# A change to a kernel

A Trainium2 kernel in Tile for eight cores. Each change is traced through the code before it is run; then its result is given, and at the end why.

## The inputs

From the reference program:

~~~python
kernel_name = 'mk_conv_preact_d2_conv_nhwc768_r4_8c146f'
_drawn_inputs = setup_float32
def setup_float32(seed: int=0):
    np.random.seed(seed)
    _w = jnp.asarray
    def _rec_inputs():
        import jax
        import jax.numpy as jnp
        _gk = jax.random.key(0)
        x = -0.0001538 + 1 * jax.random.normal(jax.random.fold_in(_gk, 1), (8, 32, 32, 192), jnp.float32)
        return x
    x = _rec_inputs()
    def _L0_conv_setup():
        import jax, jax.numpy as jnp
        import numpy as np
        DIM = 192
        NUM_HEADS = 12
        key = jax.random.key(0)
        k1, k2, k3 = jax.random.split(key, 3)
        x = jax.random.normal(k1, (8, 32, 32, DIM), dtype=jnp.float32)
        lim_qkv = float(np.sqrt(6.0 / (DIM + 3 * DIM)))
        lim_o = float(np.sqrt(6.0 / (DIM + DIM)))
        w_qkv = jax.random.uniform(k2, (DIM, 3 * DIM), jnp.float32, -lim_qkv, lim_qkv)
        w_o = jax.random.uniform(k3, (DIM, DIM), jnp.float32, -lim_o, lim_o)
        return {'x': x, 'w_qkv': w_qkv, 'w_o': w_o}
    _L0_conv_all = _L0_conv_setup()
    _L0_conv_in = {k: v for k, v in _L0_conv_all.items() if k in ('w_qkv', 'w_o')}
    del _L0_conv_all
    def _L1_conv_setup():
        import jax, jax.numpy as jnp
        import numpy as np
        DIM = 192
        NUM_BLOCKS = 4
        BLOCK = DIM // NUM_BLOCKS
        SCALE = 0.02
        def _block_mul(t, w):
            return jnp.einsum('...bd,bdk->...bk', t, w)
        key = jax.random.key(0)
        ks = jax.random.split(key, 7)
        x = jax.random.normal(ks[0], (8, 16, 16, DIM), dtype=jnp.float32)
        w1 = SCALE * jax.random.normal(ks[1], (2, NUM_BLOCKS, BLOCK, BLOCK), dtype=jnp.float32)
        b1 = SCALE * jax.random.normal(ks[2], (2, NUM_BLOCKS, BLOCK), dtype=jnp.float32)
        w2 = SCALE * jax.random.normal(ks[3], (2, NUM_BLOCKS, BLOCK, BLOCK), dtype=jnp.float32)
        b2 = SCALE * jax.random.normal(ks[4], (2, NUM_BLOCKS, BLOCK), dtype=jnp.float32)
        lim = 1.0 / np.sqrt(DIM)
        bias_w = jax.random.uniform(ks[5], (DIM, DIM), minval=-lim, maxval=lim, dtype=jnp.float32)
        bias_b = jax.random.uniform(ks[6], (DIM,), minval=-lim, maxval=lim, dtype=jnp.float32)
        return {'x': x, 'w1': w1, 'b1': b1, 'w2': w2, 'b2': b2, 'bias_w': bias_w, 'bias_b': bias_b}
    _L1_conv_all = _L1_conv_setup()
    _L1_conv_in = {k: v for k, v in _L1_conv_all.items() if k in ('w1', 'b1', 'w2', 'b2', 'bias_w', 'bias_b')}
    del _L1_conv_all
    return {'x': x, 'L0_conv_w_qkv': _L0_conv_in['w_qkv'], 'L0_conv_w_o': _L0_conv_in['w_o'], 'L1_conv_w1': _L1_conv_in['w1'], 'L1_conv_b1': _L1_conv_in['b1'], 'L1_conv_w2': _L1_conv_in['w2'], 'L1_conv_b2': _L1_conv_in['b2'], 'L1_conv_bias_w': _L1_conv_in['bias_w'], 'L1_conv_bias_b': _L1_conv_in['bias_b']}
def setup_float32(seed=0):
    import zlib
    import numpy as np
    out = dict(_drawn_inputs(seed))
    spreads = {}
    factors = {'L1_conv_w1': 3.392, 'L1_conv_b1': 8.0, 'L1_conv_w2': 2.739}
    for name, (base, spread) in spreads.items():
        noise = np.random.default_rng([zlib.crc32(name.encode()), seed]).standard_normal(out[name].shape)
        drawn = base * np.exp(spread * noise) if base else spread * noise
        out[name] = jnp.asarray(drawn.astype(out[name].dtype))
    for name, factor in factors.items():
        out[name] = (out[name] * factor).astype(out[name].dtype)
    return out
def setup_inputs():
    return {k: jnp.asarray(v).astype(jnp.bfloat16) for k, v in setup_float32(0).items()}
~~~

## The kernel

This version passes the check below.

~~~python
from collections import deque
import contextlib
import ml_dtypes
import numpy as np
import concourse.bass as bass
import concourse.tile as tile
from concourse import mybir
from concourse.libnrt import PhysicalAddress, get_dma_mask_from_physical, logical_to_physical_core_id
BF = mybir.dt.bfloat16
F32 = mybir.dt.float32
U32 = mybir.dt.uint32
ACT = mybir.ActivationFunctionType
ALU = mybir.AluOpType
RG = [list(range(8))]
PIECES = [(0, 0, 0, 64), (0, 0, 64, 128), (0, 1, 0, 128), (1, 0, 0, 128), (1, 1, 0, 64), (1, 1, 64, 128)]
SAFE = 240.0
def input_shard_spec():
    return {"x": (("core_a", "core_b", "hbm"), None, None, None)}
def _consts():
    p = np.arange(128)[:, None]
    a = np.arange(4)[None, :]
    tok = p * 4 + a
    h, w = tok // 32, tok % 32
    ke = np.arange(272)
    kh = np.concatenate([2 * (ke // 17), 2 * (ke // 17) + 1])
    kw = np.concatenate([ke % 17, ke % 17])
    th = 2 * np.pi * ((h[:, :, None] * kh + w[:, :, None] * kw) % 32) / 32.0
    fwd = np.concatenate([np.cos(th), -np.sin(th)], axis=2) / 32.0
    c = np.where((kw == 0) | (kw == 16), 1.0, 2.0) / 32.0
    thi = th.transpose(2, 1, 0).reshape(544, 512)
    ire = c[:, None] * np.cos(thi)
    iim = -c[:, None] * np.sin(thi)
    inv = np.zeros((128, 10, 512))
    for par in range(2):
        o = 272 * par
        for j in range(2):
            inv[:, 4 * par + j] = ire[o + j * 128:o + (j + 1) * 128]
            inv[:, 4 * par + 2 + j] = iim[o + j * 128:o + (j + 1) * 128]
        inv[64 * par:64 * par + 16, 8 + par] = ire[o + 256:o + 272]
        inv[64 * par + 32:64 * par + 48, 8 + par] = iim[o + 256:o + 272]
    bf = ml_dtypes.bfloat16
    g = np.kron(np.eye(16), np.ones((6, 6)) / 6144.0).astype(np.float32)
    blk = np.zeros((128, 6), np.float32)
    blk[:, 0:4] = np.kron(np.eye(4), np.ones((32, 1)))
    blk[0, 4] = blk[32, 4] = blk[64, 5] = blk[96, 5] = 1 / 6144.0
    return fwd.astype(bf), inv.astype(bf), g, blk
def kernel(tc, ins, outs):
    nc = tc.nc
    x = ins["x"]
    out = outs[0]
    fwd_np, inv_np, g_np, blk_np = _consts()
    fwd_d = nc.inline_tensor(fwd_np, name="c_fwd")
    inv_d = nc.inline_tensor(inv_np, name="c_inv")
    g_d = nc.inline_tensor(g_np, name="c_g")
    blk_d = nc.inline_tensor(blk_np, name="c_blk")
    V, S, P, T = nc.vector, nc.scalar, nc.gpsimd, nc.tensor
    W, NCH = 256, 4
    with contextlib.ExitStack() as es:
        es.enter_context(tc.manual_schedule(engines={mybir.EngineType.PE, mybir.EngineType.SP}))
        cst = es.enter_context(tc.sbuf_pool(name="cst", bufs=1))
        ppool = es.enter_context(tc.sbuf_pool(name="pp", bufs=12))
        wk = es.enter_context(tc.sbuf_pool(name="wk", bufs=2))
        dq = es.enter_context(tc.tile_pool(name="dq", bufs=1, space=bass.MemoryType.DRAM))
        xs = cst.tile([128, 2, 2, 2, 192], BF, name="xs")
        xv = x[:, :, :, :].flatten().rearrange("(s p a c) -> p s a c", s=2, p=128, a=4)
        for h, eng in ((0, nc.sync), (1, nc.scalar)):
            eng.dma_start(out=xs[:, h].rearrange("p s a c -> p s (a c)"), in_=xv[:, :, 2 * h:2 * h + 2].rearrange("p s a c -> p s (a c)"))
        def of_u(t, u):
            return t[:, u // 4, u % 2, (u // 2) % 2, :]
        warm = cst.tile([128, 512], BF, name="warm")
        V.memset(warm[:].bitcast(U32), 0)
        ident = cst.tile([128, 128], BF, name="ident")
        P.memset(ident[:], 1.0)
        P.affine_select(ident[:], ident[:], pattern=[[-1, 128]], compare_op=ALU.is_equal, fill=0.0, base=0, channel_multiplier=1)
        wqkv = cst.tile([96, 2, 576], BF, name="wqkv")
        nc.scalar.dma_start(out=wqkv[:], in_=ins["L0_conv_w_qkv"][:, :].rearrange("(a p) n -> p a n", p=96))
        blk = cst.tile([128, 6], F32, name="blk")
        nc.sync.dma_start(out=blk[:], in_=blk_d[:, :])
        gm = cst.tile([96, 96], F32, name="gm")
        nc.sync.dma_start(out=gm[:], in_=g_d[:, :])
        wo = cst.tile([96, 2, 192], BF, name="wo")
        nc.sync.dma_start(out=wo[:], in_=ins["L0_conv_w_o"][:, :].rearrange("(a p) n -> p a n", p=96))
        bw = cst.tile([96, 2, 192], BF, name="bw")
        nc.sync.dma_start(out=bw[:], in_=ins["L1_conv_bias_w"][:, :].rearrange("(a p) n -> p a n", p=96))
        w1bd = cst.tile([96, 2, 3, 96], BF, name="w1bd")
        w2bd = cst.tile([96, 2, 2, 96], BF, name="w2bd")
        wqp = cst.tile([96, 2, 12, 32], BF, name="wqp")
        wkp = cst.tile([96, 2, 12, 32], BF, name="wkp")
        V.memset(wkp[:].bitcast(U32), 0)
        V.memset(wqp[:].bitcast(U32), 0)
        ones = cst.tile([128, 32], BF, name="ones")
        V.memset(ones[:], 1.0)
        P.memset(w1bd[:].bitcast(U32), 0)
        P.memset(w2bd[:].bitcast(U32), 0)
        for hf in range(2):
            for b in range(2):
                sl = slice(48 * b, 48 * b + 48)
                nc.sync.dma_start(out=w1bd[sl, hf, 0:2, sl], in_=ins["L1_conv_w1"][:, 2 * hf + b, :, :].rearrange("r d k -> d r k"))
                nc.sync.dma_start(out=w2bd[sl, hf, :, sl], in_=ins["L1_conv_w2"][:, 2 * hf + b, :, :].rearrange("r d k -> d r k"))
        b1 = cst.tile([96, 2, 2], BF, name="b1")
        b2c = cst.tile([96, 2, 2], BF, name="b2c")
        for hf in range(2):
            nc.sync.dma_start(out=b1[:, :, hf:hf + 1], in_=ins["L1_conv_b1"][:, 2 * hf:2 * hf + 2, :].rearrange("r b k -> (b k) r").unsqueeze(2))
            nc.sync.dma_start(out=b2c[:, :, hf:hf + 1], in_=ins["L1_conv_b2"][:, 2 * hf:2 * hf + 2, :].rearrange("r b k -> (b k) r").unsqueeze(2))
        brow = cst.tile([97, 2, 2, 96], BF, name="brow")
        nc.sync.dma_start(out=brow[96:97, :, :, :], in_=ins["L1_conv_b2"][:, :, :].rearrange("r (h b) k -> h r (b k)", h=2).unsqueeze(0))
        bbrow = cst.tile([97, 192], BF, name="bbrow")
        nc.sync.dma_start(out=bbrow[96:97, :], in_=ins["L1_conv_bias_b"][:].unsqueeze(0))
        fwd = cst.tile([128, 4, 1088], BF, name="fwd")
        inv = cst.tile([128, 10, 512], BF, name="inv")
        for t in range(0, 4, 2):
            nc.sync.dma_start(out=fwd[:, t:t + 2, :], in_=fwd_d[:, t:t + 2, :])
        nc.sync.dma_start(out=inv[:], in_=inv_d[:, :, :])
        pid = nc.sync.partition_id()
        for hf in range(2):
            P.tensor_copy(wkp[:, hf, :, 0:16], wqkv[:, hf, 192:384].rearrange("p (h d) -> p h d", h=12))
        for hf in range(2):
            P.tensor_copy(wqp[:, hf, :, 0:16], wqkv[:, hf, 0:192].rearrange("p (h d) -> p h d", h=12))
        vaug = cst.tile([128, 8, 12, 17], BF, name="vaug")
        V.memset(vaug[:, :, :, 16:17], 1.0)
        mhalf = cst.tile([96, 2], F32, name="mhalf")
        P.memset(mhalf[:], -0.5)
        xT = cst.tile([96, 2, 1024], BF, name="xT")
        xn = cst.tile([96, 2, 1024], BF, name="xn")
        qT = cst.tile([128, 3, 1024], BF, name="qT")
        kT = cst.tile([128, 3, 1024], BF, name="kT")
        ats = [cst.tile([128, 2, 192], BF, name=f"at{c}") for c in range(NCH)]
        x1 = cst.tile([128, 8, 192], BF, name="x1")
        x1T = cst.tile([97, 2, 1024], BF, name="x1T")
        r1 = cst.tile([97, 2, 560], BF, name="r1")
        i1 = cst.tile([96, 2, 560], BF, name="i1")
        sums = cst.tile([96, 2, 2, NCH], F32, name="sums")
        def rstd_from(mean, ex2, name):
            var = wk.tile([96, 2], F32, name=f"var{name}", bufs=1)
            for hf in range(2):
                V.scalar_tensor_tensor(var[:, hf:hf + 1], mean[:, hf:hf + 1], mean[:, hf:hf + 1], ex2[:, hf:hf + 1], ALU.mult, ALU.subtract, reverse1=True)
            anchor["var"] = V.tensor_scalar(var[:], var[:], 0.0, 1e-5, ALU.max, ALU.add)
            rs = wk.tile([96, 2], F32, name=f"rs{name}", bufs=1)
            anchor["pow"] = P.tensor_tensor(rs[:], var[:], mhalf[:], ALU.pow)
            return rs
        anchor = {}
        def later(ins, name):
            tc.add_manual_dep(ins.ins, anchor[name].ins.name, mybir.DependencyInfo(mybir.DependencyClass.NoSync, mybir.DependencyReason.SCHED_ONLY))
        def qk_proj(dst, wp, g, c0, c1, ps, eng):
            n = c1 - c0
            for hf in range(2):
                T.matmul(ps[:, 0:n], wp[:, hf, 4 * g:4 * g + 4, :].rearrange("p h d -> p (h d)"), xn[:, hf, c0:c1], start=hf == 0, stop=hf == 1)
            if eng == 0:
                V.tensor_copy(dst[:, g, c0:c1], ps[:, 0:n])
            else:
                S.copy(dst[:, g, c0:c1], ps[:, 0:n])
        with tc.psum_pool(name="ps0", bufs=1) as ps0:
            tcols = (0, 256, 512, 1024)
            xTp = [ps0.tile([96, 2, tcols[i + 1] - tcols[i]], BF, name=f"xTp{i}") for i in range(3)]
            xsq = wk.tile([128, 2, 2, 2, 192], BF, name="xsq", bufs=1)
            for h in range(2):
                V.tensor_tensor(xsq[:, h], xs[:, h], xs[:, h], ALU.mult)
            sp = ps0.tile([128, 192], F32, name="sp")
            def col_sums(k, h):
                for a in range(2):
                    for s in range(2):
                        q = 2 * k + s
                        T.matmul(sp[32 * q:32 * q + 32, :], ones[:], (xs, xsq)[k][:, h, s, a, :], start=(h, a) == (0, 0), stop=(h, a) == (1, 1), tile_position=(0, 32 * q), skip_group_check=True)
            def tr(u):
                i = min(u // 2, 2)
                o = u * 128 - tcols[i]
                for hf in range(2):
                    T.transpose(xTp[i][:, hf, o:o + 128], of_u(xs, u)[:, hf * 96:(hf + 1) * 96], ident[:])
            col_sums(0, 0)
            tr(0)
            col_sums(0, 1)
            col_sums(1, 0)
            col_sums(1, 1)
            red = wk.tile([128, 32], F32, name="red", bufs=1)
            V.tensor_reduce(red[:], sp[:].rearrange("p (g c) -> p g c", c=6), mybir.AxisListType.X, ALU.add)
            redx = wk.tile([128, 32, 6], F32, name="redx", bufs=1)
            V.tensor_copy(redx[:], red[:].unsqueeze(2).broadcast_to([128, 32, 6]))
            tr(1)
            S.copy(xT[:, :, 0:256], xTp[0][:])
            tr(2)
            tr(3)
            S.copy(xT[:, :, 256:512], xTp[1][:])
            gp = ps0.tile([96, 2, 2], F32, name="gp")
            for hf in range(2):
                T.matmul(gp[:, hf, :], redx[:, 16 * hf:16 * hf + 16, :].rearrange("p g c -> p (g c)"), blk[:, 4:6], start=True, stop=True)
            for u in range(4, 8):
                tr(u)
            for hf in range(2):
                S.copy(xT[:, hf, 512:1024], xTp[2][:, hf, :])
            gs1 = wk.tile([96, 2, 2], F32, name="gs1", bufs=1)
            V.tensor_copy(gs1[:], gp[:])
            rs1 = rstd_from(gs1[:, :, 0], gs1[:, :, 1], "1")
            def normalize(c0, c1):
                return [V.tensor_scalar(xn[:, hf, c0:c1], xT[:, hf, c0:c1], gs1[:, hf, 0:1], rs1[:, hf:hf + 1], ALU.subtract, ALU.mult) for hf in range(2)]
            normalize(0, 256)
            wm = ps0.tile([128, 512], F32, name="wm")
            for _ in range(3):
                T.matmul(wm[:], warm[:, 0:128], warm[:], start=True, stop=True)
            kq = [ps0.tile([128, 256], F32, name=f"kq{i}") for i in range(2)]
            for hf in range(2):
                for i, w in enumerate((wkp, wqp)):
                    T.matmul(kq[i][:], w[:, hf, 0:4, :].rearrange("p h d -> p (h d)"), xn[:, hf, 0:256], start=hf == 0, stop=hf == 1)
            anchor["k"] = V.tensor_copy(kT[:, 0, 0:256], kq[0][:])
            S.copy(qT[:, 0, 0:256], kq[1][:])
            for c0, c1 in ((256, 512), (512, 1024)):
                for ins in normalize(c0, c1):
                    later(ins, "k")
        rcv, ys = {}, []
        setup = [P.memset(x1T[96:97, :, :].bitcast(U32), 0x3F803F80), P.memset(r1[0:96, :, 544:560], 0.0),
                 P.memset(r1[96:97, :, :].bitcast(U32), 0x3F803F80), P.memset(i1[:, :, 544:560], 0.0)]
        for h in range(2):
            ys.append(cst.tile([128, 2, 2, 192], BF, name=f"y{h}"))
            for s in range(2):
                rcv[h, s] = cst.tile([128, 7, 2, 192], BF, name=f"rcv{h}{s}")
                setup.append(P.memset(rcv[h, s][:].bitcast(U32), 0))
        for ins in setup:
            later(ins, "pow")
        part = cst.tile([96, 2, 4, 272], F32, name="part")
        pbf = cst.tile([96, 2, 4, 272], BF, name="pbf")
        xf = cst.tile([96, 2, 4, 272], BF, name="xf")
        w2cr = cst.tile([97, 2, 192], BF, name="w2cr")
        w2ci = cst.tile([96, 2, 192], BF, name="w2ci")
        bwT = cst.tile([96, 2, 192], BF, name="bwT")
        b1f = cst.tile([96, 2, 2], F32, name="b1f")
        psA = es.enter_context(tc.psum_pool(name="psA", bufs=1, reuse_waits="tile"))
        psM = es.enter_context(tc.psum_pool(name="psM", bufs=1, reuse_waits="tile"))
        def mbank(k):
            pool, tag = ((psM, "m"), (psA, "av"))[k]
            return pool.tile([128, 512], F32, name="mb", tag=tag)
        def v_proj(tp, k):
            ps = mbank(k)[:, 0:384].rearrange("p (t n) -> p t n", t=2)
            for i in range(2):
                t = 2 * tp + i
                for hf in range(2):
                    T.matmul(ps[:, i, :], xn[:, hf, t * 128:(t + 1) * 128], wqkv[:, hf, 384:576], start=hf == 0, stop=hf == 1)
            V.tensor_copy(vaug[:, 2 * tp:2 * tp + 2, :, 0:16], ps.rearrange("p t (h d) -> p t h d", h=12))
        def setup_w2(hf):
            def run():
                tp = psM.tile([96, 2, 96], BF, name="w2t", tag="m")
                for r in range(2):
                    T.transpose(tp[:, r, :], w2bd[:, hf, r, :], ident[0:96, 0:96])
                w2t = wk.tile([96, 2, 96], BF, name="w2ts", bufs=2)
                V.tensor_copy(w2t[:], tp[:])
                setup_state[hf] = w2t
            def run2():
                w2t = setup_state[hf]
                pp = psM.tile([97, 3, 96], F32, name="w2p", tag="m")
                T.matmul(pp[0:96, 0, :], w2t[:, 0, :], w2bd[:, hf, 1, :], start=True, stop=True)
                T.matmul(pp[0:96, 1, :], w2t[:, 1, :], w2bd[:, hf, 1, :], start=True, stop=True)
                T.matmul(pp[96:97, 2, :], b2c[:, 0, hf:hf + 1], w2bd[:, hf, 1, :], start=True, stop=True)
                later(V.tensor_copy(w2cr[0:96, hf, 0:96], w2bd[:, hf, 0, :]), "mm")
                V.tensor_copy(w2cr[0:96, hf, 96:192], pp[0:96, 0, :])
                later(V.tensor_scalar(w2ci[:, hf, 0:96], w2bd[:, hf, 1, :], -1.0, None, ALU.mult), "mm")
                V.tensor_tensor(w2ci[:, hf, 96:192], w2bd[:, hf, 0, :], pp[0:96, 1, :], ALU.subtract)
                later(V.tensor_copy(w2cr[96:97, hf, 0:96], brow[96:97, hf, 0, :]), "mm")
                V.tensor_tensor(w2cr[96:97, hf, 96:192], pp[96:97, 2, :], brow[96:97, hf, 1, :], ALU.add)
            return [run, run2]
        setup_state = {}
        def setup_misc():
            later(V.tensor_scalar(w1bd[:, :, 2, :], w1bd[:, :, 1, :], -1.0, None, ALU.mult), "mm")
            later(V.tensor_copy(b1f[:], b1[:]), "mm")
            bp = psM.tile([96, 2, 192], BF, name="bwt", tag="m")
            for ci in range(2):
                for oi in range(2):
                    T.transpose(bp[:, ci, oi * 96:(oi + 1) * 96], bw[:, oi, ci * 96:(ci + 1) * 96], ident[0:96, 0:96])
            V.tensor_copy(bwT[:], bp[:])
        order = [(c, g) for c in range(NCH) for g in range(3)]
        qkmax = cst.tile([128, 2, 3, 4], F32, name="qkmax")
        guard = {}
        def guard_abs(i, t, g, h, after):
            ins = V.tensor_reduce(qkmax[:, i, g, h:h + 1], t[:, g, h * 256:(h + 1) * 256], mybir.AxisListType.X, ALU.max, apply_absolute_value=True)
            tc.add_manual_dep(ins.ins, after.ins.name, mybir.DependencyInfo(mybir.DependencyClass.NoSync, mybir.DependencyReason.SCHED_ONLY))
        def guard_flag():
            qk = wk.tile([128, 2, 3], F32, name="qk", bufs=1)
            V.tensor_reduce(qk[:], qkmax[:], mybir.AxisListType.X, ALU.max)
            bnd = wk.tile([128, 3], F32, name="bnd", bufs=1)
            V.tensor_tensor(bnd[:], qk[:, 0, :], qk[:, 1, :], ALU.mult)
            bp = mbank(0)
            for g in range(3):
                T.matmul(bp[0:1, 4 * g:4 * g + 4], bnd[:, g:g + 1], blk[:, 0:4], start=True, stop=True)
            top = wk.tile([1, 1], F32, name="top", bufs=1)
            V.tensor_reduce(top[:], bp[0:1, 0:12], mybir.AxisListType.X, ALU.max)
            flag = wk.tile([1, 1], U32, name="flag", bufs=1)
            V.tensor_scalar(flag[:], top[:], SAFE, None, ALU.is_le)
            guard["safe"] = nc.values_load(flag[0:1, 0:1], min_val=0, max_val=1, skip_runtime_bounds_check_because="a comparison gives 0 or 1")
        banks = [(c, g, kp, j) for c, g in order for kp in range(4) for j in range(4)]
        tiles = [banks[i:i + 3] for i in range(0, len(banks), 3)]
        NT = len(tiles)
        ptiles = {}
        avp = {}
        fills = deque()
        def fill(cost, fn):
            fills.append((cost, fn))
        def post_norm(c, g, av):
            rc = wk.tile([128, 2, 4, 1], F32, name="rc")
            V.reciprocal(rc[:], av[:, :, :, 16:17])
            o = ats[c][:, :, 64 * g:64 * g + 64].rearrange("p q (j d) -> p q j d", j=4)
            V.tensor_tensor(o, av[:, :, :, 0:16], rc[:].broadcast_to([128, 2, 4, 16]), ALU.mult)
        def post_tr(c, at):
            atp = psM.tile([96, 2, W], BF, name="atp", tag="m")
            for hf in range(2):
                for q in range(2):
                    T.transpose(atp[:, hf, q * 128:(q + 1) * 128], at[:, q, hf * 96:(hf + 1) * 96], ident[:])
            aT = wk.tile([96, 2, W], BF, name="aT")
            V.tensor_copy(aT[:], atp[:])
            return aT
        def post_x1(c, aT, q, k=0):
            xp = mbank(k)[:, 0:192]
            for hf in range(2):
                T.matmul(xp, aT[:, hf, q * 128:(q + 1) * 128], wo[:, hf, :], start=hf == 0, stop=hf == 1)
            V.tensor_tensor(x1[:, 2 * c + q, :], xp, of_u(xs, 2 * c + q), ALU.add)
        def post_xeo(c):
            xeo = wk.tile([128, 2, 192], BF, name="xeo")
            V.tensor_tensor(xeo[:, 0, :], x1[:, 2 * c, :], x1[:, 2 * c + 1, :], ALU.add)
            anchor["xeo"] = V.tensor_tensor(xeo[:, 1, :], x1[:, 2 * c, :], x1[:, 2 * c + 1, :], ALU.subtract)
            return xeo
        def post_x1T(c, aT, oh, k=0):
            xtp = mbank(k)[0:96, 0:W]
            for hf in range(2):
                T.matmul(xtp, wo[:, hf, oh * 96:(oh + 1) * 96], aT[:, hf, :], start=hf == 0, stop=hf == 1)
            cs = slice(c * W, (c + 1) * W)
            V.scalar_tensor_tensor(x1T[0:96, oh, cs], xtp, 0.0, xT[:, oh, cs], ALU.add, ALU.add, accum_out=sums[:, oh, 0, c:c + 1])
            sq = wk.tile([96, W], BF, name="sqs")
            V.scalar_tensor_tensor(sq[:], x1T[0:96, oh, cs], 0.0, x1T[0:96, oh, cs], ALU.add, ALU.mult, accum_out=sums[:, oh, 1, c:c + 1])
        def post_dft(cs, xeos, hf, f):
            dp = psM.tile([96, 272], F32, name="dp", tag="m")
            for n, (c, xeo) in enumerate(zip(cs, xeos)):
                T.matmul(dp[:], xeo[:, f % 2, hf * 96:(hf + 1) * 96], fwd[:, c, f * 272:(f + 1) * 272], start=n == 0, stop=n == len(cs) - 1)
            if cs[0] == 0:
                V.tensor_copy(part[:, hf, f, :], dp[:])
            else:
                V.tensor_tensor(pbf[:, hf, f, :], dp[:], part[:, hf, f, :], ALU.add)
        xeos = {}
        def queue_post(c, at):
            st = xeos[c] = {}
            fill(430, lambda: st.update(aT=post_tr(c, at)))
            fill(320, lambda: post_x1(c, st["aT"], 0))
            fill(320, lambda: (post_x1(c, st["aT"], 1), st.update(xeo=post_xeo(c))))
            fill(430, lambda: post_x1T(c, st["aT"], 0))
            fill(430, lambda: post_x1T(c, st["aT"], 1))
            if c == 0:
                return
            cs = (0, 1) if c == 1 else (c,)
            for hf in range(2):
                for f in range(4):
                    fill(230 * len(cs), lambda hf=hf, f=f: post_dft(cs, [xeos[k]["xeo"] for k in cs], hf, f))
        ps_scores = contextlib.ExitStack()
        psS = ps_scores.enter_context(tc.psum_pool(name="psS", bufs=2, reuse_waits="tile"))
        if True:
            def emit_scores(i):
                ps = psS.tile([128, 3, 512], F32, name="sps", tag="s")
                for k in range(2):
                    for b, (c, g, kp, j) in enumerate(tiles[i]):
                        r = slice(32 * j, 32 * j + 16)
                        kt = 2 * kp + k
                        T.matmul(ps[:, b, k * W:(k + 1) * W], kT[r, g, kt * 128:(kt + 1) * 128], qT[r, g, c * W:(c + 1) * W], start=True, stop=True, tile_position=(32 * j, 0))
                pt = ppool.tile([128, 3, 2, W], BF, name="pt", tag="pt")
                S.activation(pt[:].rearrange("p a k w -> p (a k w)"), ps[:].rearrange("p a w -> p (a w)"), ACT.Exp, scale=0.25)
                ptiles[i] = pt
            def emit_av(unit):
                i, b, (c, g, kp, j) = unit
                if (kp, j) == (0, 0):
                    avp[c, g] = mbank(1)[:, 0:136].rearrange("p (q h d) -> p q h d", q=2, h=4)
                for k in range(2):
                    for q in range(2):
                        anchor["mm"] = T.matmul(avp[c, g][:, q, j, :], ptiles[i][:, b, k, q * 128:(q + 1) * 128], vaug[:, 2 * kp + k, 4 * g + j, :],
                                 start=(kp, j, k, q) == (0, 0, 0, 0), stop=(kp, j, k, q) == (3, 3, 1, 1), skip_group_check=True)
                if (kp, j) == (3, 3) and (c, g) != order[-1]:
                    post_norm(c, g, avp[c, g])
                    if g == 2 and c < NCH - 1:
                        queue_post(c, ats[c])
                    return False
                return True
            def safe_attention():
                q_d = dq.tile([12, 8, 16, 128], BF, name="q_d")
                k_d = dq.tile([12, 16, 1024], BF, name="k_d")
                v_d = dq.tile([12, 8, 128, 17], BF, name="v_d")
                a_d = dq.tile([12, 8, 128, 16], BF, name="a_d")
                for h in range(12):
                    r = slice(32 * (h % 4), 32 * (h % 4) + 16)
                    nc.sync.dma_start(out=q_d[h].rearrange("u d t -> d u t"), in_=qT[r, h // 4, :].rearrange("d (u t) -> d u t", u=8))
                    nc.sync.dma_start(out=k_d[h], in_=kT[r, h // 4, :])
                    nc.sync.dma_start(out=v_d[h].rearrange("u t d -> t u d"), in_=vaug[:, :, h, :])
                kh = wk.tile([16, 1024], BF, name="kh", bufs=1)
                vh = wk.tile([128, 8, 17], BF, name="vh", bufs=1)
                qh = wk.tile([16, 128], BF, name="qh", bufs=1)
                with tc.For_i(0, 12) as h:
                    nc.sync.dma_start(out=kh[:], in_=k_d[bass.ds(h, 1)].rearrange("o d t -> (o d) t"))
                    nc.sync.dma_start(out=vh[:], in_=v_d[bass.ds(h, 1)].rearrange("o u t d -> t (o u) d"))
                    with tc.For_i(0, 8) as u:
                        nc.sync.dma_start(out=qh[:], in_=q_d[bass.ds(h, 1), bass.ds(u, 1)].rearrange("o z d t -> (o z d) t"))
                        ps = x1b
                        for k in range(2):
                            T.matmul(ps[k][:], qh[:], kh[:, k * 512:(k + 1) * 512], start=True, stop=True)
                        nmx = wk.tile([128, 1], F32, name="nmx")
                        mx = wk.tile([128, 2], F32, name="mx")
                        for k in range(2):
                            V.tensor_reduce(mx[:, k:k + 1], ps[k][:], mybir.AxisListType.X, ALU.max)
                        V.tensor_reduce(nmx[:], mx[:], mybir.AxisListType.X, ALU.max)
                        V.tensor_scalar(nmx[:], nmx[:], -0.25, None, ALU.mult)
                        pe = wk.tile([128, 1024], BF, name="pe", bufs=1)
                        for k in range(2):
                            S.activation(pe[:, k * 512:(k + 1) * 512], ps[k][:], ACT.Exp, scale=0.25, bias=nmx[:])
                        tp = mbank(0)[:].bitcast(BF)
                        for kt in range(8):
                            T.transpose(tp[:, kt * 128:(kt + 1) * 128], pe[:, kt * 128:(kt + 1) * 128], ident[:])
                        pT = wk.tile([128, 1024], BF, name="pT", bufs=1)
                        V.tensor_copy(pT[:], tp)
                        av = mbank(0)
                        for kt in range(8):
                            T.matmul(av[:, 0:17], pT[:, kt * 128:(kt + 1) * 128], vh[:, kt, :], start=kt == 0, stop=kt == 7)
                        ri = wk.tile([128, 1], F32, name="ri")
                        V.reciprocal(ri[:], av[:, 16:17])
                        oh = wk.tile([128, 16], BF, name="oh")
                        V.tensor_scalar(oh[:], av[:, 0:16], ri[:], None, ALU.mult)
                        nc.sync.dma_start(out=a_d[bass.ds(h, 1), bass.ds(u, 1)].rearrange("o z t d -> (o z t) d"), in_=oh[:])
                for c in range(NCH):
                    for q in range(2):
                        nc.sync.dma_start(out=ats[c][:, q, :].rearrange("t (h d) -> t h d", h=12), in_=a_d[:, 2 * c + q, :, :].rearrange("h t d -> t h d"))
                for c in range(NCH - 1):
                    queue_post(c, ats[c])
                while fills:
                    fills.popleft()[1]()
                c, g = order[-1]
                V.tensor_copy(avp[c, g][:, :, :, 0:16], ats[c][:, :, 64 * g:64 * g + 64].rearrange("p q (j d) -> p q j d", j=4))
                V.memset(avp[c, g][:, :, :, 16:17], 1.0)
                preload(0)
            units = [(kT, wkp, 0, o) for o in (256, 512, 768)] + [(qT, wqp, 1, 0)] + [(kT, wkp, 1, o) for o in (0, 256, 512, 768)]
            units += [None] * 4 + [(qT, wqp, 2, 0)] + [(kT, wkp, 2, o) for o in (0, 256, 512, 768)]
            units += [(qT, wqp, g, o) for o in (256, 512, 768) for g in range(3)]
            units = deque(units)
            n_unit = [0, 0]
            def proj_unit():
                u, k = units.popleft(), n_unit[0] % 2
                n_unit[0] += 1
                if u is None:
                    v_proj(n_unit[1], k)
                    n_unit[1] += 1
                else:
                    d, w, g, o = u
                    qk_proj(d, w, g, o, o + 256, mbank(k), 0)
            fill(430, setup_misc)
            for hf in range(2):
                for fn in setup_w2(hf):
                    fill(250, fn)
            riders = deque((i, t, g, h) for i, t in enumerate((qT, kT)) for g in range(3) for h in range(4))
            avq = deque()
            for i in range(NT):
                emit_scores(i)
                avq.extend((i, b, u) for b, u in enumerate(tiles[i]))
                if units:
                    if i < 2:
                        T.matmul(mbank(1)[:], warm[:, 0:128], warm[:], start=True, stop=True)
                    for _ in range(min(3, len(units))):
                        proj_unit()
                    continue
                ready = sum(t <= i - 2 for t, _, _ in avq)
                cost = fills[0][0] if fills and ready <= 14 else 0
                n = (690 - cost) // 108
                while n > 0 and avq and avq[0][0] <= i - 2:
                    n -= 1
                    if not emit_av(avq.popleft()):
                        break
                if cost:
                    fills.popleft()[1]()
                if i >= 14 and riders:
                    guard_abs(*riders.popleft(), anchor["mm"])
                    if not riders:
                        fills.appendleft((100, guard_flag))
            ps_scores.close()
            psT = es.enter_context(tc.psum_pool(name="psT", bufs=6, reuse_waits="tile"))
            def tbank():
                return psT.tile([128, 512], F32, name="tb", tag="t")
            pieces = [(hf, f) for f in (0, 2, 1, 3) for hf in range(2)]
            dps = {}
            def preload(k):
                hf, f = pieces[k]
                T.matmul(dps[k][0:96, 0:272], ident[0:96, 0:96], pbf[:, hf, f, :], start=True, stop=True)
            while fills:
                fills.popleft()[1]()
            while avq[0][0] < NT - 1:
                emit_av(avq.popleft())
            for k in range(3):
                dps[k] = tbank()
            for _ in range(2):
                T.matmul(dps[0][:], warm[:, 0:128], warm[:], start=True, stop=True)
            preload(0)
            while avq:
                emit_av(avq.popleft())
            c = NCH - 1
            xtb, x1b = tbank(), [tbank(), tbank()]
            with tc.If(guard["safe"] == 0, name="guard"):
                safe_attention()
            for q in range(2):
                T.matmul(x1b[q][:, 0:192], ident[:], of_u(xs, 2 * (NCH - 1) + q), start=True, stop=True)
            post_norm(*order[-1], avp[order[-1]])
        aT = post_tr(c, ats[c])
        dps[3] = mbank(1)
        for k in range(1, 4):
            preload(k)
        cs = slice(c * W, (c + 1) * W)
        for oh in range(2):
            for hf in range(2):
                T.matmul(xtb[0:96, oh * W:(oh + 1) * W], wo[:, hf, oh * 96:(oh + 1) * 96], aT[:, hf, :], start=hf == 0, stop=hf == 1)
        for q in range(2):
            for hf in range(2):
                T.matmul(x1b[q][:, 0:192], aT[:, hf, q * 128:(q + 1) * 128], wo[:, hf, :], start=False, stop=hf == 1, skip_group_check=True)
        for oh in range(2):
            anchor["x1T"] = V.scalar_tensor_tensor(x1T[0:96, oh, cs], xtb[0:96, oh * W:(oh + 1) * W], 0.0, xT[:, oh, cs], ALU.add, ALU.add, accum_out=sums[:, oh, 0, c:c + 1])
        for q in range(2):
            S.copy(x1[:, 2 * c + q, :], x1b[q][:, 0:192])
        xeo = wk.tile([128, 2, 192], BF, name="xeo")
        for par, op in enumerate((ALU.add, ALU.subtract)):
            later(V.tensor_tensor(xeo[:, par, :], x1[:, 2 * c, :], x1[:, 2 * c + 1, :], op), "x1T")
        for oh in range(2):
            sq = wk.tile([96, W], BF, name="sqs")
            anchor["sq"] = S.activation(sq[:], x1T[0:96, oh, cs], ACT.Square, accum_out=sums[:, oh, 1, c:c + 1])
        wmb = mbank(0)
        for _ in range(2):
            T.matmul(wmb[:], warm[:, 0:128], warm[:], start=True, stop=True)
        w1s = cst.tile([96, 2, 3, 96], BF, name="w1s")
        bwTs = cst.tile([97, 2, 192], BF, name="bwTs")
        dc = wk.tile([96, 2, 1], F32, name="dc", bufs=1)
        def dft_last(k):
            hf, f = pieces[k]
            if k not in dps:
                dps[k] = tbank()
                preload(k)
            T.matmul(dps[k][0:96, 0:272], xeo[:, f % 2, hf * 96:(hf + 1) * 96], fwd[:, c, f * 272:(f + 1) * 272], start=False, stop=True, skip_group_check=True)
        def dft_read(k):
            hf, f = pieces[k]
            lo = 1 if f == 0 else 0
            if k in (4, 6, 7):
                later(V.tensor_copy(xf[:, hf, f, lo:], dps[k][0:96, lo:272]), "var")
            else:
                later(S.copy(xf[:, hf, f, lo:], dps[k][0:96, lo:272]), "sq")
            if f == 0:
                V.tensor_copy(dc[:, hf, :], dps[k][0:96, 0:1])
        for k in range(2):
            dft_last(k)
            dft_read(k)
        gp2 = mbank(0)[0:96, 0:16]
        T.matmul(gp2, gm[:], sums[:].rearrange("p a b c -> p (a b c)"), start=True, stop=True)
        gs2 = wk.tile([96, 2, 2], F32, name="gs2", bufs=1)
        V.tensor_reduce(gs2[:].rearrange("p a b -> p (a b)"), gp2.rearrange("p (ab c) -> p ab c", c=NCH), mybir.AxisListType.X, ALU.add)
        rs2 = rstd_from(gs2[:, :, 0], gs2[:, :, 1], "2")
        for k in range(2, 8):
            dft_last(k)
            dft_read(k)
        for hf in range(2):
            V.tensor_scalar(w1s[:, hf, :, :], w1bd[:, hf, :, :], rs2[:, hf:hf + 1], None, ALU.mult)
        later(V.scalar_tensor_tensor(xf[:, :, 0, 0:1], gs2[:, :, 0:1], -32.0, dc[:], ALU.mult, ALU.add), "var")
        mneg = wk.tile([96, 2], BF, name="mneg", bufs=1)
        later(V.tensor_scalar(mneg[:], gs2[:, :, 0:1].rearrange("p a b -> p (a b)"), -1.0, None, ALU.mult), "var")
        for hf in range(2):
            V.tensor_scalar(bwTs[0:96, hf, :], bwT[:, hf, :], rs2[:, hf:hf + 1], None, ALU.mult)
        def mlp1(par, hf):
            fs = slice(272 * par, 272 * par + 272)
            rp = tbank()[0:96, 0:272]
            T.matmul(rp, w1s[:, hf, 0, :], xf[:, hf, par, :], start=True, stop=False)
            T.matmul(rp, w1s[:, hf, 2, :], xf[:, hf, 2 + par, :], start=False, stop=True)
            S.activation(r1[0:96, hf, fs], rp, ACT.Relu, bias=b1f[:, 0, hf:hf + 1])
            ip = tbank()[0:96, 0:272]
            T.matmul(ip, w1s[:, hf, 1, :], xf[:, hf, par, :], start=True, stop=False)
            T.matmul(ip, w1s[:, hf, 0, :], xf[:, hf, 2 + par, :], start=False, stop=True)
            V.tensor_scalar(i1[:, hf, fs], ip, b1f[:, 1, hf:hf + 1], 0.0, ALU.add, ALU.max)
        Y = cst.tile([128, 9, 192], BF, name="Y")
        def mlp2(par, j):
            fs = slice(272 * par + j * 128, 272 * par + (j + 1) * 128)
            yp = tbank()[:, 0:384].rearrange("p (h n) -> p h n", h=2)
            for hf in range(2):
                T.matmul(yp[:, hf, :], r1[:, hf, fs], w2cr[:, hf, :], start=True, stop=False)
                T.matmul(yp[:, hf, :], i1[:, hf, fs], w2ci[:, hf, :], start=False, stop=True)
            ypv = yp.rearrange("p h (r c) -> p h r c", r=2)
            S.copy(Y[:, 4 * par + j, :].rearrange("p (h c) -> p h c", h=2), ypv[:, :, 0, :])
            V.tensor_copy(Y[:, 4 * par + 2 + j, :].rearrange("p (h c) -> p h c", h=2), ypv[:, :, 1, :])
        def mlp2_rest():
            yp = tbank()[:, 0:192].rearrange("p (h c) -> p h c", h=2)
            for par in range(2):
                fs = slice(272 * par + 256, 272 * par + 288)
                for ri in range(2):
                    q = 64 * par + 32 * ri
                    for hf in range(2):
                        T.matmul(yp[q:q + 32, hf, :], r1[:, hf, fs], w2cr[:, hf, 96 * ri:96 * ri + 96], start=True, stop=False, tile_position=(0, q))
                        T.matmul(yp[q:q + 32, hf, :], i1[:, hf, fs], w2ci[:, hf, 96 * ri:96 * ri + 96], start=False, stop=True, tile_position=(0, q))
            S.copy(Y[:, 8, :].rearrange("p (h c) -> p h c", h=2), yp)
        bx = cst.tile([128, 4, 2, 192], F32, name="bx")
        bps = {}
        def residual(a, bank):
            bp = bank[:, 0:384].rearrange("p (s n) -> p s n", s=2)
            for s in range(2):
                T.matmul(bp[:, s, :], ident[:], x1[:, 2 * a + s, :], start=s == 0, stop=False, skip_group_check=True)
            return bp
        def bias_tile(a):
            bp = bps.get(a)
            if bp is None:
                bp = residual(a, tbank())
            for s in range(2):
                ts = slice((2 * a + s) * 128, (2 * a + s + 1) * 128)
                T.matmul(bp[:, s, :], x1T[0:96, 0, ts], bwTs[0:96, 0, :], start=False, stop=False, skip_group_check=True)
                T.matmul(bp[:, s, :], x1T[0:97, 1, ts], bwTs[0:97, 1, :], start=False, stop=s == 1, skip_group_check=True)
            S.copy(bx[:, a, :, :], bp)
        bps[0] = residual(0, mbank(1))
        bps[1] = residual(1, mbank(0))
        mlp1(0, 0)
        mlp1(0, 1)
        rowp = tbank()
        for hf in range(2):
            T.matmul(rowp[96:97, 0:192], mneg[:, hf:hf + 1], bwTs[0:96, hf, :], start=hf == 0, stop=hf == 1)
        V.tensor_tensor(bwTs[96:97, 1, :], rowp[96:97, 0:192], bbrow[96:97, :], ALU.add)
        mlp1(1, 0)
        mlp1(1, 1)
        bias_tile(0)
        mlp2(0, 0)
        mlp2(0, 1)
        mlp2(1, 0)
        mlp2(1, 1)
        mlp2_rest()
        bias_tile(1)
        def inv_tile(a):
            ts = slice(a * 128, (a + 1) * 128)
            ep, op = tbank()[:, 0:192], tbank()[:, 0:192]
            for par, ps in ((0, ep), (1, op)):
                for j in range(4):
                    T.matmul(ps, inv[:, 4 * par + j, ts], Y[:, 4 * par + j, :], start=j == 0, stop=False)
                T.matmul(ps, inv[:, 8 + par, ts], Y[:, 8, :], start=False, stop=True)
            t = wk.tile([128, 2, 192], F32, name="t")
            def finish(s):
                ins = V.tensor_tensor(t[:, s, :], ep, bx[:, a, s, :], ALU.add)
                if s == 1 and a % 2 == 1:
                    later(ins, 0)
                ins = V.tensor_tensor(ys[a // 2][:, s, a % 2, :], t[:, s, :], op, (ALU.add, ALU.subtract)[s])
                if a % 2 == 1:
                    anchor[s] = ins
                return ins
            finish(0)
            return finish
        for a in range(4):
            fin = inv_tile(a)
            if a % 2 == 0:
                fin0 = fin
            else:
                for f in (fin0, fin):
                    later(f(1), 0)
            if 0 < a < 3:
                bias_tile(a + 1)
        ov = out[:, :, :, :].flatten().rearrange("(r s p a c) -> p r s a c", r=8, s=2, p=128, a=4)
        with tc.collective(replica_groups=RG, shared_outs=[r[:] for r in rcv.values()], sems=len(PIECES)) as cc:
            for arm in tc.SwitchCoreId([mybir.EngineType.Pool]):
                rank = arm.logical % 8
                base = arm.logical - rank
                p0 = logical_to_physical_core_id(base, arm.node_id_4)
                if rank:
                    pa = PhysicalAddress.from_phys(p0, node_id=arm.node_id_4)
                    mask = get_dma_mask_from_physical(int(arm) % 128, p0)
                    for i, (h, s, q0, q1) in enumerate(PIECES):
                        cc.remote_dma(rcv[h, s][q0:q1, rank - 1].rearrange("p a c -> p (a c)"), ys[h][q0:q1, s].rearrange("p a c -> p (a c)"),
                                      remote_sem=cc.sems[i], pid=pa.pnc, routing_id=pa.rid, dma_engine_mask=mask)
                else:
                    cc.wait_entry_barrier(synchronizes=[r[:] for r in rcv.values()])
                    tot = sum(bin(get_dma_mask_from_physical(logical_to_physical_core_id(base + r, arm.node_id_4), p0)).count("1") for r in range(1, 8))
                    for i, (h, s, q0, q1) in enumerate(PIECES):
                        cc.wait_inc(cc.sems[i], tot, acquire=[rcv[h, s][q0:q1]])
            def own(h):
                for s in range(2):
                    nc.sync.dma_start(out=ov[:, 0, s, 2 * h:2 * h + 2, :], in_=ys[h][:, s], cond=pid == 0)
            own(0)
            for i, (h, s, q0, q1) in enumerate(PIECES):
                nc.sync.dma_start(out=ov[q0:q1, 1:8, s, 2 * h:2 * h + 2, :], in_=rcv[h, s][q0:q1], cond=pid == 0)
                if i == 1:
                    own(1)
~~~

## The check

Each version is built for the chip and then run in the instruction-level simulator with its race detector on. The run must end, and the outputs must be finite and agree with the reference within bounds. A version can fail by a data race, a semaphore race, a deadlock, NaN or inf, wrong values, a read of memory that it has not written, or a refusal by the build. The simulator fills memory that was never written with NaN and refuses most reads of bytes that still belong to an earlier tile. Tile gives a tile its slot at its first write; tiles of one tag take their slots in the order in which the code first writes them, while other ready work may be reordered; a deadlock over slots is found when the kernel is built.

## Change 1, to the kernel above

~~~diff
--- before.py
+++ after.py
@@ -58,7 +58,7 @@
     with contextlib.ExitStack() as es:
         es.enter_context(tc.manual_schedule(engines={mybir.EngineType.PE, mybir.EngineType.SP}))
         cst = es.enter_context(tc.sbuf_pool(name="cst", bufs=1))
-        ppool = es.enter_context(tc.sbuf_pool(name="pp", bufs=12))
+        ppool = es.enter_context(tc.sbuf_pool(name="pp", bufs=15))
         wk = es.enter_context(tc.sbuf_pool(name="wk", bufs=2))
         dq = es.enter_context(tc.tile_pool(name="dq", bufs=1, space=bass.MemoryType.DRAM))
         xs = cst.tile([128, 2, 2, 2, 192], BF, name="xs")
@@ -193,9 +193,6 @@
             def normalize(c0, c1):
                 return [V.tensor_scalar(xn[:, hf, c0:c1], xT[:, hf, c0:c1], gs1[:, hf, 0:1], rs1[:, hf:hf + 1], ALU.subtract, ALU.mult) for hf in range(2)]
             normalize(0, 256)
-            wm = ps0.tile([128, 512], F32, name="wm")
-            for _ in range(3):
-                T.matmul(wm[:], warm[:, 0:128], warm[:], start=True, stop=True)
             kq = [ps0.tile([128, 256], F32, name=f"kq{i}") for i in range(2)]
             for hf in range(2):
                 for i, w in enumerate((wkp, wqp)):
@@ -425,10 +422,12 @@
                 V.tensor_copy(avp[c, g][:, :, :, 0:16], ats[c][:, :, 64 * g:64 * g + 64].rearrange("p q (j d) -> p q j d", j=4))
                 V.memset(avp[c, g][:, :, :, 16:17], 1.0)
                 preload(0)
-            units = [(kT, wkp, 0, o) for o in (256, 512, 768)] + [(qT, wqp, 1, 0)] + [(kT, wkp, 1, o) for o in (0, 256, 512, 768)]
-            units += [None] * 4 + [(qT, wqp, 2, 0)] + [(kT, wkp, 2, o) for o in (0, 256, 512, 768)]
-            units += [(qT, wqp, g, o) for o in (256, 512, 768) for g in range(3)]
-            units = deque(units)
+            def k_units(g, *blocks):
+                return [(kT, wkp, g, 256 * b) for b in blocks]
+            def q_units(b, *groups):
+                return [(qT, wqp, g, 256 * b) for g in groups]
+            units = deque(k_units(0, 1, 2, 3) + q_units(0, 1) + k_units(1, 0, 1) + [None] + k_units(1, 2, 3) + [None]
+                          + q_units(0, 2) + k_units(2, 0) + [None] + k_units(2, 1) + [None] + k_units(2, 2, 3))
             n_unit = [0, 0]
             def proj_unit():
                 u, k = units.popleft(), n_unit[0] % 2
@@ -439,19 +438,23 @@
                 else:
                     d, w, g, o = u
                     qk_proj(d, w, g, o, o + 256, mbank(k), 0)
+            for b in range(1, NCH):
+                for d, w, g, o in q_units(b, 0, 1, 2):
+                    fill(430, lambda d=d, w=w, g=g, o=o: qk_proj(d, w, g, o, o + 256, mbank(0), 0))
             fill(430, setup_misc)
             for hf in range(2):
                 for fn in setup_w2(hf):
                     fill(250, fn)
             riders = deque((i, t, g, h) for i, t in enumerate((qT, kT)) for g in range(3) for h in range(4))
             avq = deque()
+            room = 200
             for i in range(NT):
                 emit_scores(i)
                 avq.extend((i, b, u) for b, u in enumerate(tiles[i]))
                 if units:
-                    if i < 2:
-                        T.matmul(mbank(1)[:], warm[:, 0:128], warm[:], start=True, stop=True)
-                    for _ in range(min(3, len(units))):
+                    room += 690
+                    while units and room >= (430 if units[0] else 640):
+                        room -= 430 if units[0] else 640
                         proj_unit()
                     continue
                 ready = sum(t <= i - 2 for t, _, _ in avq)
~~~

### Trace

1. The diff, hunk by hunk.
 - `ppool` goes from 12 to 15 bufs; a `pt` tile is 3·2·256·2 = 3072 B per partition, so SBUF grows by 9216 B.
 - The PSUM tile `wm` and its three warm matmuls leave `ps0`.
 - `units` is rebuilt. It keeps the K blocks, the four V entries and Q block 0 of groups 1 and 2. The nine Q units at offsets 256, 512 and 768 are dropped from it.
 - Those nine Q projections become `fill(430, ...)` entries at the head of `fills`, ahead of `setup_misc`, using `mbank(0)`.
 - The loop over `units` is paced by `room` (start 200, plus 690 per trip; 430 per projection, 640 per V unit) instead of three per trip, and the two warm matmuls on `mbank(1)` in trips 0 and 1 go.

2. Space. The large `cst` tiles (`rcv` 21504, `inv` 10240, `fwd` 8704, `part` 8704, `qT` and `kT` 6144 each, `bx` 6144, and the smaller ones) come to about 130 KB. `pp` is now 46080 B and `wk` is roughly 18 KB. The total is near 194 KB. The Trainium skill's SBUF page gives about 208 KiB usable, so this fits with more than 5 KiB to spare.

3. Removing `wm`. Does any line read it? None does. `warm` itself is still written by `V.memset(warm[:].bitcast(U32), 0)` and read by the later warm matmuls. The `mbank(1)` warm tiles had no reader either. No data edge is lost.

4. Run the `units` loop.
 - i=0: room 890, K(0,1) and K(0,2), leaving 30.
 - i=1: 720, K(0,3), leaving 290.
 - i=2: 980, Q block 0 of group 1 and K(1,0), leaving 120.
 - i=3: 810, K(1,1), leaving 380, below 640 for V.
 - i=4: 1070, V and K(1,2), leaving 0.
 - i=5: 690, K(1,3), leaving 260.
 - i=6: 950, V, leaving 310.
 - i=7: 1000, Q block 0 of group 2 and K(2,0), leaving 140.
 - i=8: 830, V, leaving 190.
 - i=9: 880, K(2,1), leaving 450.
 - i=10: 1140, V and K(2,2), leaving 70.
 - i=11: 760, K(2,3), and `units` is empty.
 Trips 0 to 11 all end in `continue`; trip 12 is the first to reach AV work or a fill.

5. Are the operands for chunk 0 written before their scores? Tile i holds banks 3i to 3i+2, and each (c, g) has 16 banks, four per `kp`.
 - Tile 1 (bank 4) needs K(0,1), tile 2 (bank 8) K(0,2): both trip 0.
 - Tile 4 (bank 12) needs K(0,3): trip 1.
 - Tile 5 (bank 16) needs Q group 1 and K(1,0): trip 2.
 - Tile 6 (bank 20) needs K(1,1): trip 3. Tile 8 (bank 24) needs K(1,2): trip 4. Tile 9 (bank 28) needs K(1,3): trip 5.
 - Tile 10 (bank 32) needs Q group 2 and K(2,0): trip 7.
 - Tile 12 (bank 36) needs K(2,1): trip 9. Tile 13 (bank 40) needs K(2,2): trip 10. Tile 14 (bank 44) needs K(2,3): trip 11.
 Every chunk 0 score has its writer in an earlier trip.

6. V units: the counter `n_unit[1]` runs 0 to 3, so all of `vaug` is written by trip 10, before the first `emit_av` in trip 12.

7. `pt` slots. Tile 15 reuses tile 0's slot. Tile 0 is banks 0 to 2, consumed by AV matmuls in trip 12, ahead of the scores of trip 15 in the written PE order. Fifteen tiles are held at trip 14, exactly the pool. No cycle appears here.

8. Chunk 1. Bank 48 is (c=1, g=0), so tile 16 (banks 48 to 50) reads `qT[r, g, c * W:(c + 1) * W]` = `qT[r, 0, 256:512]`. The only line that now writes it is the first fill, `qk_proj(qT, wqp, 0, 256, 512, ...)`. Does that fill run in trips 12 to 15? The gate is `cost = fills[0][0] if fills and ready <= 14 else 0`, where `ready` counts queued AV banks with t <= i - 2. With cost 0, n = 690 // 108 = 6.
 - i=12: tiles 0 to 10 ready, 33; banks 0 to 5 go.
 - i=13: 36 - 6 = 30; banks 6 to 11 go.
 - i=14: 39 - 12 = 27; banks 12 to 15 go, then the break after bank 15.
 - i=15: 42 - 16 = 26; banks 16 to 21 go.
 All four exceed 14, so `if cost:` never pops a fill.

9. Continue until the gate opens. i=16: 45 - 22 = 23, six go. i=17: 48 - 28 = 20, four go (bank 31 breaks). i=18: 51 - 32 = 19, six go. i=19: 54 - 38 = 16, six go. i=20: 57 - 44 = 13, and the first fill finally runs. Its write to `qT[:, 0, 256:512]` thus follows `emit_scores(16)` to `emit_scores(20)` in the code.

10. Could another writer or reordering close this? In `ps0`, `S.copy(qT[:, 0, 0:256], kq[1][:])` covers block 0 only, and the remaining units write block 0 only for groups 1 and 2. No memset of `qT` exists. PE is under `manual_schedule`, so the fill's matmuls stay behind tile 16's. Dependencies follow code order, making the later copy a write after the read. `qT` is a single-buffer `cst` tile whose columns 256 to 512 have no earlier contents.

11. The guard riders read `qT` columns of later blocks too: from trip 14, `guard_abs` takes h=0, then h=1 of group 0 in trip 15, before any such fill. That VectorE reduction over `qT[:, 0, 256:512]` also precedes its writer, so there is a second unwritten read, even one trip sooner in code order.

12. Ranking. The chunk 0 operands, V, slots and space all close. The certain fault on every schedule is the read of `qT[:, 0, 256:512]` by the trip 15 rider and by tile 16's scores before its only writer runs in trip 20. The bytes are NaN-filled, so NaN would follow through Exp, but the root and first event is the read of never-written memory. The forecast is that class.

Verdict before the run: it reads memory that it has not written, or goes out of bounds (chance of passing: 3 in 100).

### Result

The version read memory that it had not written, or went out of bounds.

~~~text
concourse.bass_interp.WorkerFailure: Worker process crashed during simulation: 1 (exit code 1), 2 (exit code 1), 3 (exit code 1), 4 (exit code 1), 5 (exit code 1), 6 (exit code 1), 7 (exit code 1), 8 (exit code 1)
Worker 1 raised RuntimeError: Attempt to read data for sbuf tensor qT_170 (id: 29) accessed memory that's uninitialized
(The other workers' errors are in this exception's `raised`, and on stderr.)
~~~

## Trying a fix

Step 8 found this fault, and step 11 its companion. The message's `qT_170` is `qT`, whose columns 256 to 512 await the first fill while `ready` exceeds 14. The repair needs a deadline for each deferred Q projection and guard riders placed behind their writers.

~~~diff
--- before.py
+++ after.py
@@ -446,7 +446,8 @@
                 for fn in setup_w2(hf):
                     fill(250, fn)
-            riders = deque((i, t, g, h) for i, t in enumerate((qT, kT)) for g in range(3) for h in range(4))
+            riders = deque((i, t, g, h) for i, t in ((1, kT), (0, qT)) for h in range(4) for g in range(3))
             avq = deque()
             room = 200
+            due = deque(16 * k // 3 for k in range(3, 3 * NCH))
             for i in range(NT):
                 emit_scores(i)
@@ -459,5 +460,5 @@
                     continue
                 ready = sum(t <= i - 2 for t, _, _ in avq)
-                cost = fills[0][0] if fills and ready <= 14 else 0
+                cost = fills[0][0] if fills and (ready <= 14 or (due and i + 2 >= due[0])) else 0
                 n = (690 - cost) // 108
                 while n > 0 and avq and avq[0][0] <= i - 2:
@@ -466,4 +467,6 @@
                         break
                 if cost:
+                    if due:
+                        due.popleft()
                     fills.popleft()[1]()
                 if i >= 14 and riders:
~~~

Block 1 of Q is forced in trips 14, 19 and 24, before tiles 16, 21 and 26. The other six follow by trip 34, before tile 32 and later ones need them. The K riders take trips 14 to 25, the Q riders 26 to 37, each block behind its writer. Forced trips still emit two AV banks, so tile 15 finds 14 banks consumed where its slot needs three. The remaining risk is a later fault that the first hid. Chance of passing: 88 in 100.

The patched version passed the check.

The run confirms that both kinds of reader now follow their writers in the simulator; the patched version was not run on a chip. The patch cures the fault and keeps the nine Q projections in `fills`. It gives up the backlog gate in trips 14, 19 and 24, which emit two AV banks each. No run tested the rider hunk alone, and a wait of each Q rider on `due` would be another place to mend.

## Why change 1 failed

A buffer written once needs its writer ahead of every reader in the written order, since dependencies follow that order. A deferred projection must therefore be sure to run before its first reader. The backlog gate here opened only in trip 20, too late for tile 16; a deadline is one way to assure the order. Before the change, all 26 `units` ran three per trip and finished in trip 8, ahead of every rider and every chunk 1 score. A chip (not run) would be harmed: the scores of tiles 16 to 21 would use leftover bytes of `qT`, giving wrong attention for chunk 1 unless the guard took the safe path.

The trace in hindsight. The forecast was right, by the right cause. Steps 8 and 9 decided it: recounted, the `ready` series, the breaks at banks 15 and 31 and the first fill in trip 20 all hold.

One sentence of step 7 is false: fifteen tiles are not held at trip 14, since the AV work of trips 12 and 13 has by then consumed banks 0 to 11, which are tiles 0 to 3. Its conclusion that no slot cycle appears stands.

Step 11's second unwritten read, the trip 15 rider, is real. The forced fill of trip 14 alone would put that block's writer ahead of the trip 15 rider, but the old rider order would then read block 2 of group 0 in trip 16, and its fill runs only in trip 26. The new order removes these reads too: the K riders take trips 14 to 25, and the Q riders then go block by block behind the projections. The failing run settles that `qT` was the unwritten buffer, but not which of the two reads stopped it. Step 2's total was an estimate, though the run got past the build.

To carry over. When a producer moves from an unconditional loop into a queue gated by a backlog count, run the gate by hand to its first opening and compare that trip with every consumer's trip, side readers such as guard reductions included.
